# A change to a kernel

A Trainium2 kernel in raw Bass. Each change is traced through the code before it is run; then its result is given, and at the end why.

## The inputs

From the reference program:

~~~python
kernel_name = 'mk_seq_postln_d1_jaxref_r8_20e676'
_drawn_inputs = setup_inputs
def setup_inputs(seed: int=0):
    np.random.seed(seed)
    _w = jnp.asarray
    def _L0_attn_setup():
        import jax, jax.numpy as jnp
        import numpy as np
        N_HEAD = 32
        ROPE_BASE = 10000.0
        def _rope_cos_sin(T, n_elem, dtype):
            theta = 1.0 / ROPE_BASE ** (jnp.arange(0, n_elem, 2, dtype=dtype) / n_elem)
            seq_idx = jnp.arange(T, dtype=dtype)
            idx_theta = jnp.outer(seq_idx, theta)
            idx_theta2 = jnp.concatenate([idx_theta, idx_theta], axis=-1)
            return (jnp.cos(idx_theta2), jnp.sin(idx_theta2))
        def _apply_rope(x, cos, sin):
            d2 = x.shape[-1] // 2
            rot = jnp.concatenate([-x[..., d2:], x[..., :d2]], axis=-1)
            return x * cos + rot * sin
        key = jax.random.key(seed)
        k1, k2, k3, k4 = jax.random.split(key, 4)
        B, T, C = (1, 256, 512)
        s_in = 1.0 / np.sqrt(C)
        return {'x': jax.random.normal(k1, (B, T, C), jnp.float32), 'w_attn': jax.random.normal(k2, (3 * C, C), jnp.float32) * s_in, 'w_proj': jax.random.normal(k3, (C, C), jnp.float32) * s_in, 'adapter_wte': jax.random.normal(k4, (10, C), jnp.float32), 'gating': jnp.ones((1,), jnp.float32)}
    _L0_attn_in = _L0_attn_setup()
    def _L0_ffn_setup():
        import jax, jax.numpy as jnp
        import numpy as np
        TOP_K = 2
        SCALING = 32.0 / 64.0
        key = jax.random.key(seed)
        ks = jax.random.split(key, 6)
        Bsz, S, Din, Dout, R, E = (4, 256, 512, 512, 64, 16)
        x = jax.random.normal(ks[0], (Bsz, S, Din), dtype=jnp.float32)
        base_w = jax.random.normal(ks[1], (Dout, Din), dtype=jnp.float32) * 0.02
        base_b = jax.random.normal(ks[2], (Dout,), dtype=jnp.float32) * 0.02
        A = jax.random.normal(ks[3], (R, Din), dtype=jnp.float32) * (1.0 / np.sqrt(Din))
        B = jax.random.normal(ks[4], (E, Dout, R), dtype=jnp.float32) * 0.02
        router_w = jax.random.normal(ks[5], (E, Din), dtype=jnp.float32) * 0.02
        return {'x': x, 'base_w': base_w, 'base_b': base_b, 'A': A, 'B': B, 'router_w': router_w}
    _L0_ffn_in = _L0_ffn_setup()
    _d = {'L0_attn_x': _L0_attn_in['x'], 'L0_attn_w_attn': _L0_attn_in['w_attn'], 'L0_attn_w_proj': _L0_attn_in['w_proj'], 'L0_attn_adapter_wte': _L0_attn_in['adapter_wte'], 'L0_attn_gating': _L0_attn_in['gating'], 'L0_ffn_base_w': _L0_ffn_in['base_w'], 'L0_ffn_base_b': _L0_ffn_in['base_b'], 'L0_ffn_A': _L0_ffn_in['A'], 'L0_ffn_B': _L0_ffn_in['B'], 'L0_ffn_router_w': _L0_ffn_in['router_w']}
    _x0 = _d['L0_attn_x']
    _d['L0_attn_x'] = jax.random.normal(jax.random.fold_in(jax.random.key(seed), 1), (2, 1024, 512), dtype=_x0.dtype)
    del _x0
    return _d
def setup_inputs(seed=0):
    import zlib
    import numpy as np
    out = dict(_drawn_inputs(seed))
    spreads = {}
    factors = {'L0_ffn_base_b': 3.179}
    for name, (base, spread) in spreads.items():
        noise = np.random.default_rng([zlib.crc32(name.encode()), seed]).standard_normal(out[name].shape)
        drawn = base * np.exp(spread * noise) if base else spread * noise
        out[name] = jnp.asarray(drawn.astype(out[name].dtype))
    for name, factor in factors.items():
        out[name] = (out[name] * factor).astype(out[name].dtype)
    return out
~~~

## The kernel

This version passes the check below. Parts that the changes do not touch are left out, as marked.

~~~python
from contextlib import ExitStack
import concourse.bass as bass
from concourse import mybir
F32 = mybir.dt.float32
F32R = mybir.dt.float32r
I32 = mybir.dt.int32
ALU = mybir.AluOpType
ACT = mybir.ActivationFunctionType
AX = mybir.AxisListType
NB, T, C, H = 2, 1024, 512, 32
HD = C // H
J = 10
E, R = 16, 64
P = 128
CC = C // P
TT = 512
NTT = T // TT
BANK = 512
HG = 4
GB = H // HG
G = NB * GB
QT = T // P
PARTS = 2
TERMS = [(0, 0), (1, 0), (0, 1)]
KR = len(TERMS) * HD
KX = KR + 2
HALF = P // 2
NEG = -3.0e38
VW = 32
# ... lines 30 to 34 left out
MAX_BANKS = [
# ... lines 36 to 41 left out
    [(6, 0, 4)],
    [(7, 0, 4)],
# ... lines 44 to 79 stand in the diff
    return LAST_COPY_AT if g == G - 1 else COPY_AT
def norm_chunk(g):
    return LAST_NORM_CHUNK if g == G - 1 else NORM_CHUNK
SLOTS = NMX + 3
def place_slots():
    first, norm_at, calc_at, rows_at, slot, tiles = [], [], None, None, 0, 0
    for c in range(SCORE_BANKS):
        first.append(slot)
# ... lines 88 to 100 stand in the diff
def max_tile(slot):
    n = LEAD + slot - sum(a < slot for a in NORM_AT) - (ROWS_AT < slot)
    return 1 + n // NMX, n % NMX
def held(g, slot):
    if slot in NORM_AT:
        return g + NORM_OF[NORM_AT.index(slot)][0] >= 0
    return g + (1 if slot == ROWS_AT else max_tile(slot)[0]) < G
PRO = NMX + 1 + LEAD
USE0 = [PRO]
for _g in range(G):
    USE0.append(USE0[-1] + sum(held(_g, n) for n in range(SLOTS)))
MAX_TOTAL = USE0[G] + 1
def use_of(g, slot):
    return USE0[g] + sum(held(g, n) for n in range(slot))
def norm_use(g, i):
# ... lines 116 to 138 stand in the diff
CW = [("w_projT", 0), ("base_wT", 0), ("B_T", 0), ("B_T", CC)]
def runs(pick):
# ... lines 141 to 148 left out
LOADS = 2 * (len(runs(0)) + len(runs(1)))
SOFT_ORDER = [(0, 0), (1, 0), (0, 1), (2, 0), (1, 1), (3, 0), (2, 1), (3, 1)]
SOFT_STEPS = (1, 4)
SOFT_TILE = 4 * sum(SOFT_STEPS)
def soft_before(a_, part_):
    return sum(SOFT_STEPS[p_] for _, p_ in SOFT_ORDER[:SOFT_ORDER.index((a_, part_))])
def first_slots(c):
    return min(FIRST[c], max(0, 2 * ((c - LEAD_CHUNKS[-1] - 2) // 2)))
def drive_tiles(eng, step):
    for j in range(4):
        step(j, j % 2)
    with eng.Fori(0, NTC // 2 - 3) as i:
# ... lines 161 to 164 left out
def build(nc, d):
    with ExitStack() as ctx:
        def sem(name):
            return ctx.enter_context(nc.semaphore(name))
        def psum(name, cols, dt=F32):
            return ctx.enter_context(nc.psum_tensor(name, [P, cols], dt))
        def sb(stack, name, shape, dt=F32):
            return stack.enter_context(nc.sbuf_tensor(name, shape, dt))
# ... lines 173 to 177 left out
        mx = [sb(ctx, f"mx{i}", [P, 2, HG, QT]) for i in range(3)]
# ... lines 179 to 181 left out
        v_all = sb(ctx, "v_all", [P, G, QT, HG * HD])
# ... lines 183 to 211 left out
        bc = ctx.enter_context(ExitStack())
# ... lines 213 to 223 left out
        qs, ks = [None] * 3, [None] * 3
        for i in range(3):
            qs[i] = sb(bc, f"qs{i}", [P, 2, T], F32R)
            ks[i] = sb(bc, f"ks{i}", [P, 2, T], F32R)
        vb = [sb(bc, f"vb{i}", [P, QT, HG, VW]) for i in range(3)]
# ... lines 229 to 235 stand in the diff
            return (flat if flat.dtype == dt else flat.bitcast(dt))[:, i * C:(i + 1) * C]
        yth, ytl = ([rows_of(qs[2], 2 * n + i).rearrange("p (c n) -> p c n", c=CC) for i in range(2)] for n in range(2))
        gth, gtl = (ks[2][:, i].rearrange("p (c n) -> p c n", c=8) for i in range(2))
# ... lines 239 to 255 left out
        with ExitStack() as b:
            pt = [sb(b, f"pt{i}", [P, HG, BANK]) for i in range(PT_BUFS)]
# ... lines 258 to 267 left out
        def half(i, dt=None):
            return bank[i // 2][:, 512 * (i % 2):512 * (i % 2) + 512]
        def max_out(use):
            if use >= USE0[G - 1]:
                return half(X_BANK if use < USE0[G] else FF_BANK[1])
            if EARLY[1] <= use <= NMX:
# ... lines 274 to 279 stand in the diff
            return not isinstance(value, int) or value > 0
# ... lines 281 to 283 left out
        def S(name):
            if name not in s:
                s[name] = sem(name)
            return s[name]
# ... lines 288 to 308 left out
        def slot_of(g):
            return 2 * g % 3
        def issue_group(eng, g, slot, done):
            for dst, src, pick in ((qs[slot], q_parts, 0), (ks[slot], k_parts, 1)):
                heads = src[g * HG:(g + 1) * HG].rearrange("(r a) s d t -> a s d r t", a=2)
                for r, n, p0 in runs(pick):
                    for par in range(2):
                        r0 = HALF * par + HD * r
# ... lines 317 to 319 left out
        def _(sp):
# ... lines 321 to 354 left out
            def load_ones(slots, done):
                sp.wait_ge(S("ones_set"), 1)
                for i in slots:
                    for par in range(2):
                        r0 = HALF * par
                        sp.dma_start(ks[i][r0 + KR:r0 + KX].rearrange("s r (q t) -> s (r q) t", t=P).bitcast(F32),
                                     ones[:].bitcast(F32)).then_inc(S(done), 16)
            def store_max(g, use):
                sp.wait_ge(S("max_read"), reads_before(use) + 1)
                for par in range(2):
                    r0 = HALF * par
# ... lines 366 to 399 left out
                sp.dma_start(wst[n], d[name].rearrange("(c p) n -> p c n", p=P)[:, k0:k0 + CC]).then_inc(S(f"cw{n}_ld"), 16)
# ... lines 401 to 410 stand in the diff
                    sp.wait_ge(S("max_read"), reads_before(MAX_TOTAL))
                    sp.dma_start(ar_raw, d["arT"].rearrange("(c p) n -> p c n", p=P)).then_inc(S("ar_ld"), 16)
# ... lines 413 to 419 stand in the diff
                    store_max(g + 1, use_of(g, ROWS_AT))
# ... lines 421 to 425 left out
            def store_out(t, m):
                sp.wait_ge(S("out_built"), t + 1)
# ... lines 428 to 434 stand in the diff
                    load_xin(j + 1, 1 - m)
# ... lines 436 to 441 left out
        def _(gp):
            gp.nop().then_inc(S("y_added"), HEAD["y_added"])
            gp.memset(ones[:].bitcast(F32), 1.0).then_inc(S("ones_set"), 1)
            gp.nop().then_inc(S("part_low"), HEAD["part_low"])
            def remainder(tau, j):
                gp.wait_ge(S("part_high"), 4 * tau + j + 1)
                gp.tensor_tensor(part[j % 2][:, 1], rope[j % 2][:], part[j % 2][:, 0], ALU.subtract).then_inc(S("part_low"), 1)
# ... lines 449 to 455 stand in the diff
                                 rden[:, q0:q0 + nq].unsqueeze(3).to_broadcast([P, nq, HG, HD]), ALU.mult).then_inc(S("y_divided"), 1)
                gp.wait_ge(S("y_divided"), k + 1)
                ydst = y_all[:, g, q0:q0 + nq].rearrange("p q n -> p (q n)")
                gp.tensor_tensor(ydst, ydst, ynew[:, q0:q0 + nq].rearrange("p q h e -> p (q h e)"),
# ... lines 460 to 466 stand in the diff
            for tau in range(TILES):
                for j in range(NU):
                    remainder(tau, j)
            gp.wait_ge(S("unit_full"), HEAD["unit_full"] + NU * TILES)
            gp.wait_ge(S("value_read"), HEAD["value_read"] + NV * (TILES - 1))
            for i in range(3):
                gp.memset(vb[i][:, :, :, HD:HD + 1], 1.0).then_inc(S("v_set"), 1)
                gp.memset(vb[i][:, :, :, HD + 1:VW], 0.0).then_inc(S("v_set"), 1)
# ... lines 475 to 501 stand in the diff
                    if HG * (st - 1) < norm_chunk(g)[1] <= HG * st and g < G - 1:
                        normalise(g, 0)
                if g == G - 1:
# ... lines 505 to 511 stand in the diff
                    gp.wait_ge(S("out_built"), t - 1)
                if isinstance(t, int) and t == 0:
                    gp.wait_ge(S("bias_ld"), 16)
                gp.tensor_tensor(xb[m], x1[m], bias[:], ALU.add).then_inc(S("x1_biased"), 1)
            def expand(t, m):
                gp.wait_ge(S("combine"), t + 1)
                gp.wait_ge(S("hidden"), t + 1)
                if ahead(t - 1):
                    gp.wait_ge(S("g_transposed"), t - 1)
                gp.tensor_tensor(gbuf[m][:], comb[m][:].unsqueeze(2).to_broadcast([P, E, R]),
                                 hr[m][:].unsqueeze(1).to_broadcast([P, E, R]), ALU.mult).then_inc(S("g_built"), 1)
# ... lines 523 to 530 left out
        def _(act):
# ... lines 532 to 615 left out
                    to_groups(11, y_out(3))
# ... lines 617 to 623 stand in the diff
            def copy_out(g, i):
# ... lines 625 to 631 stand in the diff
                bb, qt = t >> 3, t & 7
                if not isinstance(t, int):
                    bb = nc.s_assert_within(bb, 0, NB - 1, skip_runtime_bounds_check_because="t < NB * QT")
# ... lines 635 to 637 left out
            def hi_x(t, m):
                act.wait_ge(S("x1_transposed"), t + 1)
                act.copy(x_parts(t, m)[0].rearrange("p c n -> p (c n)"), x_bank(t)).then_inc(S("x1_high"), 1)
# ... lines 641 to 647 left out
            def router_exp(t, m):
                act.wait_ge(S("router_neg_max"), t + 1)
                act.copy(hr[m][:], router_bank(t)[:, 0:R]).then_inc(S("hidden"), 1)
                act.activation(ex[m][:], router_bank(t)[:, R:R + E], ACT.Exp, bias=sm[:, 8 + 2 * m:9 + 2 * m], scale=1.0,
                               accum_out=sm[:, 9 + 2 * m:10 + 2 * m]).then_inc(S("router_exp"), 1)
# ... lines 653 to 661 stand in the diff
                            copy_out(g + back, i)
                    n, k = g * SCORE_BANKS + c, NS * g + st
# ... lines 664 to 674 left out
                    if g == G - 1 and c == ROUTER_EXP_AT:
                        router_exp(0, 0)
# ... lines 677 to 686 stand in the diff
                act.copy(WEIGHTS[3][0], wst[3]).then_inc(S("b_high"), 1)
# ... lines 688 to 694 stand in the diff
                    hi_x(1, 1)
# ... lines 696 to 710 left out
                if not sure and j == 3:
                    act.wait_ge(S("y_added"), HEAD["y_added"] + len(NORM) * G)
# ... lines 713 to 716 left out
        def _(ve):
# ... lines 718 to 792 left out
            def soft_scale(tau, a_):
                m, n = 4 * tau + a_, SOFT_TILE * tau + soft_before(a_, 1)
                ve.wait_ge(S("adapter_exp"), m + 1)
                ve.tensor_reduce(asum[:, 1], asb[a_ % 2][:], AX.X, ALU.add).then_inc(S("adapter_step"), 1)
# ... lines 797 to 799 left out
                ve.tensor_scalar(asum[:, 3], asum[:, 2], gate[:, 0:1], None, ALU.mult).then_inc(S("adapter_step"), 1)
                ve.wait_ge(S("adapter_step"), n + 3)
                ve.tensor_tensor(pa[a_][:], asb[a_ % 2][:], asum[:, 3].unsqueeze(2).to_broadcast([P, H, J]),
                                 ALU.mult).then_inc(S("adapter_step"), 1)
            def max_bank(g, w, use):
                pr, par, pieces = max_of(w)
# ... lines 806 to 811 stand in the diff
                    if k0 + nk == qt + 1:
                        last = ve.tensor_tensor_reduce(blk, blk, cmask[:, BANK - nk * P:], 1.0, NEG, ALU.add, ALU.max,
                                                       mx[m][:, 0, h, qt:qt + 1])
                    else:
                        last = ve.tensor_reduce(mx[m][:, 1, h, qt:qt + 1], blk, AX.X, ALU.max)
# ... lines 817 to 822 stand in the diff
                ve.wait_ge(S("max_joined"), g + 1)
                rows = mall[:].rearrange("p (a n) -> p a n", a=2)
                ve.tensor_scalar(mneg[:, :, 0], rows, -1.0, None, ALU.mult).then_inc(S("max_neg_high"), 1)
                ve.wait_ge(S("max_neg_high"), g + 1)
                ve.scalar_tensor_tensor(out=mneg[:, :, 1], in0=rows, scalar=-1.0, in1=mneg[:, :, 0],
                                        op0=ALU.mult, op1=ALU.subtract).then_inc(S("max_negated"), 1)
            def copy_rows(g, use):
                ve.wait_ge(S("max_full"), use + 1)
                ve.tensor_copy(mrow[g % 3][:], max_out(use)[0:2 * HG * QT, 0:P]
                               ).then_inc(S("max_read"), 1)
# ... lines 833 to 868 left out
            def invert(g, i):
                q0, nq = NORM[i]
                k = len(NORM) * g + i
# ... lines 872 to 878 stand in the diff
                for slot in range(SLOTS if g < G - 1 else 0):
                    if slot == CALC_AT and g + 1 < G:
                        max_rows(g + 1, use_of(g, slot))
# ... lines 882 to 888 stand in the diff
                    else:
                        n, w = max_tile(slot)
# ... lines 891 to 896 left out
            def split(n):
                ve.wait_ge(S(f"cw{n}_ld"), 16)
                ve.tensor_copy(WEIGHTS[n][0], wst[n]).then_inc(S("cweight_high"), 1)
                ve.wait_ge(S("cweight_high"), 1)
# ... lines 901 to 910 stand in the diff
                ve.wait_ge(S("b_high"), 1)
                ve.tensor_tensor(WEIGHTS[3][1], wst[3], WEIGHTS[3][0], ALU.subtract).then_inc(S("b_low"), 1)
            def hi_y(t, m):
                ve.wait_ge(S("y_transposed"), t + 1)
                ve.tensor_copy(yth[m].rearrange("p c n -> p (c n)"), half(Y_BANK)).then_inc(S("y_high"), 1)
# ... lines 916 to 983 left out
            def route(t, m):
# ... lines 985 to 1031 left out
                ve.tensor_scalar(comb[m][:], rt[:, 5], sm[:, 68:69], 0.5, ALU.mult, ALU.mult).then_inc(S("combine"), 1)
# ... lines 1033 to 1039 left out
            ve.wait_ge(S("score_full"), (G - 1) * SCORE_BANKS)
# ... lines 1041 to 1048 left out
            invert(G - 1, 0)
            first_b_high()
# ... lines 1051 to 1057 stand in the diff
                if not sure and j == NTC + 1:
                    lo_g(j - 2)
# ... lines 1060 to 1083 left out
        def _(pe):
# ... lines 1085 to 1155 left out
            def a_trans(tau, a_, w):
                out = v_use(tau, w)
                pe.wait_ge(S("adapter_step"), SOFT_TILE * tau + soft_before(a_, 1) + SOFT_STEPS[1])
                src = pa[a_][:].rearrange("p h j -> p (h j)")
# ... lines 1160 to 1168 left out
            def free_bank(use):
                if use >= USE0[G - 1]:
                    pe.wait_ge(S("max_read"), reads_before(MAX_TOTAL))
                    pe.wait_ge(S("out_copied"), NORM_USES.index(use))
                elif use < EARLY[1]:
                    if use >= 2:
                        pe.wait_ge(S("max_read"), use - 1)
                elif use < NMX + 1:
                    n = use - EARLY[1]
                    if n >= MAX_BUFS:
                        pe.wait_ge(S("max_read"), use - MAX_BUFS + 1)
                    elif LATE_BANKS[n] < 2:
                        pe.wait_ge(S("unit_read"), HEAD["unit_read"] + 4 * (NU * TILES - 1))
                elif use <= NMX + MAX_BUFS:
# ... lines 1183 to 1194 stand in the diff
                    pe.wait_ge(S("ones0_ld"), 16 * 2)
                if g == 1 and c == 0:
                    pe.wait_ge(S("ones_ld"), 16 * 4)
# ... lines 1198 to 1210 stand in the diff
                    col += nk * P
                last.then_inc(S("max_full"), 1)
            def group_max(g, w, use):
                if w == 0:
                    pe.wait_ge(S(f"qk{g % 3}"), 16 * LOADS * (g // 3 + 1))
# ... lines 1216 to 1218 left out
            def trans_rows(g, use):
# ... lines 1220 to 1223 left out
                pe.transpose(out[0:2 * HG * QT, 0:P], mneg[:].rearrange("p a s n -> p (a s n)").bitcast(F32),
                             ident[:]).then_inc(S("max_full"), 1)
            early = [0]
            def early_max():
                w = early[0]
                if w == 0:
                    pe.wait_ge(S("qk_early"), 16 * LOADS)
# ... lines 1231 to 1297 left out
            def trans_out(g, i):
                q0, nq = NORM[i]
# ... lines 1300 to 1302 left out
                out = free_bank(norm_use(g, i))
# ... lines 1304 to 1325 stand in the diff
                for c in range(SCORE_BANKS):
                    if g == 0 and c in LEAD_CHUNKS:
# ... lines 1328 to 1330 left out
                    for slot in range(slots[c], slots[c + 1]):
# ... lines 1332 to 1336 left out
                        elif slot == ROWS_AT:
# ... lines 1338 to 1344 stand in the diff
                        back, i = NORM_OF[norm_chunk(g).index(c)]
# ... lines 1346 to 1393 left out
            def ar(t, m, parts=range(CC)):
# ... lines 1395 to 1401 left out
                if isinstance(t, int) and t == 1:
                    pe.wait_ge(S("exp_done"), G * SCORE_BANKS)
# ... lines 1404 to 1410 left out
            def first_tiles(c):
                if c == X_AT:
                    t_x(0, 0)
                if c in ROUTER_AT:
                    half_ = ROUTER_AT.index(c)
# ... lines 1416 to 1418 left out
                for t in range(2):
                    if c == Y_AT[t]:
                        t_y(t, t)
                    if c in PROJ_AT[t]:
# ... lines 1423 to 1433 stand in the diff
                if ahead(t):
                    pe.wait_ge(S("g_low"), t)
                else:
                    pe.wait_ge(S("exp_done"), G * SCORE_BANKS)
# ... lines 1438 to 1441 left out
            def base(t, m):
                if ahead(t - 1):
                    pe.wait_ge(S("ff_summed"), t - 1)
                elif isinstance(t, int) and t == 0:
                    pe.wait_ge(S("y_copied"), len(NORM) * G)
                else:
                    pe.wait_ge(S("out_copied"), len(NORM) * G)
# ... lines 1449 to 1502 left out
def kernel(L0_attn_x, L0_attn_w_attn, L0_attn_w_proj, L0_attn_adapter_wte, L0_attn_gating, L0_ffn_base_w,
# ... lines 1504 to 1509 left out
    qk = w[:2 * C].reshape(2, 2, 16, 2, 8, C).transpose(0, 1, 3, 2, 4, 5).reshape(2 * C, C)
# ... lines 1511 to 1530 left out
~~~

## The check

Each version is built for the chip and then run in the instruction-level simulator with its race detector on. The run must end, and the outputs must be finite and agree with the reference within bounds. A version can fail by a data race, a semaphore race, a deadlock, NaN or inf, wrong values, a read of memory that it has not written, or a refusal by the build. The simulator fills memory that was never written with NaN and refuses most reads of bytes that still belong to an earlier tile.

## Change 1, to the kernel above

~~~diff
--- before.py
+++ after.py
@@ -44,36 +44,68 @@
     [(7, 4, 4)],
 ]
 NMB = len(MAX_BANKS)
+JOINED, EXCESS = 7, 8
+BANK_ORDER = [[2, 6, 0, 1, 4, EXCESS, 3, 5, JOINED], [0, EXCESS, 5, 3, 1, 2, JOINED, 6, 4]]
+EXCESS_FROM = 4
+EXCESS_LAG = 1
+EXCESS_AT = [3, 5, 10, 16]
+NEGATE_STEP = 5
 NMX = HG * NMB
 LEAD = 8
 ROWS_LAG = 2
 NORM_LAG = 3
 NORM = [(0, 4), (4, 4)]
-STEPS = [(0, 0), (0, 3), (0, 1), (0, 2)] + [(1, kb) for kb in (0, 7, 1, 6, 2, 5, 3, 4)]
-NS = len(STEPS)
-LAST_STEP = [max(n for n in range(NS) if STEPS[n][0] == hf) for hf in range(2)]
+def width(hf, kb):
+    return min(BANK, (hf + 1) * BANK - kb * P)
+def whole(hf, kb):
+    return [[(h, hf, kb, 0)] for h in range(HG)]
+def joint(hf, kb, kb2):
+    return [[(h, hf, kb, 0), (h, hf, kb2, width(hf, kb))] for h in range(HG)]
+def halves(*blocks):
+    return [[(h, hf, kb, 0), (h + 2, hf, kb, width(hf, kb))] for hf, kb in blocks for h in range(2)]
+TILE_STEPS = [whole(0, 0), halves((0, 2), (1, 6)), joint(0, 1, 3), whole(1, 0), joint(1, 5, 7), whole(1, 1),
+              whole(1, 4), whole(1, 2), whole(1, 3)]
+NS = len(TILE_STEPS)
 SCORE_BANKS = HG * NS
 SCORE_BUFS, MAX_BUFS, PT_BUFS = 3, 4, 6
-DIAGONAL = [n for n in range(NS) if STEPS[n][1] // 4 == STEPS[n][0]]
-def queries(st):
-    hf, kb = STEPS[st]
-    return max(hf * BANK, kb * P), (hf + 1) * BANK
-def width(st):
-    return queries(st)[1] - queries(st)[0]
+PLACE = {(hf, kb, h): (st, i, col) for st, chunks in enumerate(TILE_STEPS) for i, pieces in enumerate(chunks)
+         for h, hf, kb, col in pieces}
+assert all(sum(width(hf, kb) for _, hf, kb, _ in pieces) == BANK for chunks in TILE_STEPS for pieces in chunks)
+VALUE_STEPS = [(0, [0]), (0, [2]), (0, [1, 3]), (1, [0]), (1, [6]), (1, [5, 7]), (1, [1]), (1, [4]), (1, [2]), (1, [3])]
+NPV = len(VALUE_STEPS)
+LAST_VALUE = [max(i for i, (hf, _) in enumerate(VALUE_STEPS) if hf == half_) for half_ in range(2)]
+def tile_of(i):
+    hf, kbs = VALUE_STEPS[i]
+    return PLACE[hf, kbs[0], 0][0]
+def chunks_of(i):
+    hf, kbs = VALUE_STEPS[i]
+    return sorted({PLACE[hf, kb, h][1] for kb in kbs for h in range(HG)})
+def last_chunk(i):
+    return HG * tile_of(i) + chunks_of(i)[-1]
+READ_UP = [1 + max(i for i in range(NPV) if tile_of(i) == st) for st in range(NS)]
+LAST_OF_PT = [max(st for st in range(NS) if (NS * (G - 1) + st) % PT_BUFS == i) for i in range(PT_BUFS)]
+MASKED = sorted((i for i, (hf, kbs) in enumerate(VALUE_STEPS) if any(kb // 4 == hf for kb in kbs)), key=last_chunk)
 def max_of(w):
     pr, r = divmod(w, 2 * NMB)
-    return pr, r % 2, MAX_BANKS[r // 2]
-VALUES_AT = [13, 17, 19, 22, 26, 33, 37, 42, 44, 48, 51, 57]
-COPY_AT = [23, 58]
-PAIRS_AT = [0, 2, 6, 7, 11, 13, 16, 18, 22, 23, 26, 28, 31, 33, 37, 41, 42, 46]
-NORM_CHUNK = [30, 35]
+    return pr, 1 - r % 2, MAX_BANKS[BANK_ORDER[pr][r // 2]]
+def bank_of(w):
+    pr, r = divmod(w, 2 * NMB)
+    return BANK_ORDER[pr][r // 2]
+def excess(g, w):
+    return g >= EXCESS_FROM and bank_of(w) == EXCESS
+def joined(g, w):
+    return g >= EXCESS_FROM and bank_of(w) == JOINED
+VALUES_AT = [9, 12, 17, 20, 22, 27, 30, 34, 38, 42]
+COPY_AT = [18, 43]
+MAX_AT = [1, 2, 2, 4, 5, 6, 6, 7, 9, 9, 9, 11, 11, 11, 12, 14, 14, 16, 17, 17, 17, 19, 20, 22, 22, 23, 25, 26, 26, 27, 31, 31, 31, 33, 33, 35]
+NORM_CHUNK = [15, 31]
 NORM_OF = [(-1, 1), (0, 0)]
-assert all(a < b for a, b in zip(VALUES_AT, VALUES_AT[1:])) and VALUES_AT[-1] - SCORE_BANKS < VALUES_AT[0]
-assert COPY_AT[0] + SCORE_BUFS <= VALUES_AT[LAST_STEP[0] + 1]
-assert COPY_AT[1] - SCORE_BANKS + SCORE_BUFS <= VALUES_AT[0] and COPY_AT[0] < SCORE_BANKS <= COPY_AT[1]
-LAST_VALUES_AT = [15, 21, 27, 31, 36, 39, 41, 42, 45, 48, 49, 50]
-LAST_COPY_AT = [32, 58]
-LAST_NORM_CHUNK = [13, 39]
+assert all(a <= b for a, b in zip(VALUES_AT, VALUES_AT[1:])) and VALUES_AT[-1] - SCORE_BANKS < VALUES_AT[0]
+assert COPY_AT[0] < VALUES_AT[LAST_VALUE[0] + 1]
+assert COPY_AT[1] - SCORE_BANKS < VALUES_AT[0] and COPY_AT[0] < SCORE_BANKS <= COPY_AT[1]
+LAST_VALUES_AT = [11, 14, 20, 23, 27, 29, 31, 33, 36, 37]
+LAST_COPY_AT = [24, 44]
+LAST_NORM_CHUNK = [10, 29]
 def values_at(g):
     return LAST_VALUES_AT if g == G - 1 else VALUES_AT
 def copy_at(g):
@@ -88,13 +120,13 @@
         if c in NORM_CHUNK:
             norm_at.append(slot)
             slot += 1
-        for _ in range(PAIRS_AT.count(c)):
+        for _ in range(MAX_AT.count(c)):
             if tiles == NMX - LEAD:
                 calc_at = slot
             if tiles == NMX - LEAD + ROWS_LAG:
                 rows_at = slot
                 slot += 1
-            slot, tiles = slot + 2, tiles + 2
+            slot, tiles = slot + 1, tiles + 1
     assert slot == SLOTS and tiles == NMX
     return first + [SLOTS], norm_at, calc_at, rows_at
 FIRST, NORM_AT, CALC_AT, ROWS_AT = place_slots()
@@ -116,23 +148,37 @@
     if i == 0:
         return use_of(g, NORM_AT[1])
     return use_of(g + 1, NORM_AT[0]) if g + 1 < G else USE0[G]
+def slots_with(kind, g):
+    return [n for n in range(SLOTS) if n != ROWS_AT and n not in NORM_AT and held(g, n) and kind(g + max_tile(n)[0], max_tile(n)[1])]
+EXCESS_USES = [use_of(_g, n) for _g in range(G) for n in slots_with(excess, _g)]
+EXCESS_CHUNK = {n: EXCESS_LAG + max(c for c in range(SCORE_BANKS) if FIRST[c] <= n) for n in slots_with(excess, EXCESS_FROM)}
+assert len(EXCESS_CHUNK) == HG and all(max_tile(n)[0] == 1 for n in EXCESS_CHUNK)
 NORM_USES = [norm_use(_g, i) for _g in range(G) for i in range(len(NORM))]
 def reads_before(use):
-    return use - sum(n < use for n in NORM_USES)
+    return use - sum(n < use for n in NORM_USES) - sum(n < use for n in EXCESS_USES)
+def excess_before(g):
+    return sum(len(slots_with(excess, n)) for n in range(min(g, G)))
+def joins_read(g):
+    return reads_before(use_of(g, slots_with(joined, g)[-1])) + 1
+def head_of(w):
+    pr, par, _ = max_of(w)
+    return 2 * par + pr
+EXCESS_HEADS = [head_of(max_tile(n)[1]) for n in slots_with(excess, EXCESS_FROM)]
 NTC = NB * QT
 EARLY = (14, 20)
 EARLY_AT = [[(1, 1), (1, 3), (2, 1), (2, 2), (3, 0), (3, 1), (3, 3)], [(1, 1), (1, 2), (1, 3)]]
 LATE_ROTATE = (22, 26)
 LATE_BANKS = [6, 7, 0, 1]
-KEEP_CHUNKS = [3, 5, 8, 11]
-KEEP_PAIRS = [23, 28]
+KEEP_CHUNKS = [2, 4, 6, 8]
+KEEP_MAXIMA = [17, 22]
 LEAD_FIRST = 3
 LEAD_CHUNKS = [2]
-Y_AT = [0, 7]
-PROJ_AT = [(6, 12, 19, 20), (25, 29, 33, 35)]
-X_AT, ROUTER_AT, Y2_AT = 34, (40, 42), 44
-HIGH_X_AT, ROUTER_EXP_AT, TILE_Y_AT, HIGH_Y_AT = 34, 47, 38, 45
-SPLIT_GROUP = G - 4
+Y_AT = [0, 5]
+PROJ_AT = [(4, 9, 14, 15), (19, 22, 25, 26)]
+X_AT, ROUTER_AT, Y2_AT = 26, (30, 32), 33
+HIGH_X_AT, ROUTER_EXP_AT, TILE_Y_AT, HIGH_Y_AT = 26, 35, 29, 34
+SPLIT_GROUPS = [7, 9, 11, 13]
+SPLIT_STEP = 7
 Y_BANK, PROJ_BANK, X_BANK, ROUTER_BANK, FF_BANK = 3, 4, 5, 2, (7, 6)
 LAST_EXPANDED = 6
 WARM_UP = 6
@@ -229,7 +275,8 @@
         yts = sb(bc, "yts", [P, T])
         rden = sb(bc, "rden", [P, QT, HG])
         ynew = sb(bc, "ynew", [P, QT, HG, HD])
-        yrow = [sb(bc, f"yrow{i}", [P, BANK]) for i in range(len(NORM))]
+        yrow = [sb(bc, f"yrow{i}", [P, 4, HG, HD + 1]) for i in range(len(NORM))]
+        nq = sb(bc, "nq", [P, 2, P], F32R)
         def rows_of(buf, i, dt=F32R):
             dims = "p a t" if len(buf.shape) == 3 else "p a b c"
             flat = buf[:].rearrange(f"{dims} -> p ({dims[2:]})")
@@ -274,6 +321,8 @@
                 return half(LATE_BANKS[(use - EARLY[1]) % MAX_BUFS])
             return half(6 + use % 2) if use < EARLY[1] else half(SCORE_BUFS + use % MAX_BUFS)
         values_out = half(SCORE_BUFS + MAX_BUFS)
+        def excess_buf(g, h):
+            return v_all[:, g + 1 - HG + h].rearrange("p q n -> p (q n)")
         block = ctx.enter_context(nc.Block())
         s = {}
         def ahead(value):
@@ -401,10 +450,11 @@
             def sp_group(g):
                 if g + 2 < G:
                     load_group(g + 2)
-                if g == SPLIT_GROUP - 1:
-                    sp.wait_ge(S("v_built"), GB)
+                if g == SPLIT_GROUPS[0]:
+                    sp.wait_ge(S("max_read"), joins_read(6))
                     load_weight(0)
                 if g == G - 2:
+                    sp.wait_ge(S("max_read"), joins_read(10))
                     load_weight(1)
                     sp.dma_start(rev[:], d["rev"]).then_inc(S("rev_ld"), 16)
                 if g == G - 1:
@@ -413,7 +463,7 @@
                     sp.wait_ge(S("v_built"), G)
                     for n in (2, 3):
                         load_weight(n)
-                    sp.wait_ge(S("pv_done"), (G - 1) * NS)
+                    sp.wait_ge(S("pv_done"), (G - 1) * NPV)
                     load_xin(0, 0)
                     load_xin(1, 1)
                 if g + 1 < G:
@@ -428,7 +478,7 @@
                 sp.dma_start(o_d[bass.ds(t * P, P), :], outb[m][:]).then_inc(S(f"ost{m}"), 16)
             for g in range(G):
                 sp_group(g)
-            sp.wait_ge(S("pv_done"), NS * G)
+            sp.wait_ge(S("pv_done"), NPV * G)
             sp.dma_start(bias[:], d["base_b"].partition_broadcast(P)).then_inc(S("bias_ld"), 16)
             def sp_c(j, m):
                 if not isinstance(j, int) or 1 <= j < NTC - 1:
@@ -449,7 +499,7 @@
             def normalise(g, i):
                 q0, nq = NORM[i]
                 k = len(NORM) * g + i
-                src = yrow[i][:, 0:nq * P].rearrange("p (q h e) -> p q h e", q=nq, h=HG)
+                src = yrow[i]
                 gp.wait_ge(S("den_inverted"), k + 1)
                 gp.wait_ge(S("y_added"), HEAD["y_added"] + k)
                 gp.tensor_tensor(ynew[:, q0:q0 + nq], src[:, :, :, 0:HD],
@@ -460,7 +510,7 @@
                                  ALU.add).then_inc(S("y_added"), 1)
             def build_v(g):
                 if g >= 3:
-                    gp.wait_ge(S("pv_done"), NS * (g - 2))
+                    gp.wait_ge(S("pv_done"), NPV * (g - 2))
                 gp.wait_ge(S("v_set"), 6)
                 gp.tensor_copy(vb[g % 3][:, :, :, 0:HD], v_all[:, g].rearrange("p q (h e) -> p q h e", e=HD)
                                ).then_inc(S("v_built"), 1)
@@ -475,27 +525,55 @@
             build_v(0)
             gp.wait_ge(S("part_low"), HEAD["part_low"] + 4 * TILES)
             def tile_y(t):
-                gp.wait_ge(S("pv_done"), (G - 2) * NS)
+                gp.wait_ge(S("pv_done"), (G - 2) * NPV)
                 gp.wait_ge(S("y_added"), HEAD["y_added"] + len(NORM) * GB)
                 gp.tensor_copy(ytile[t].rearrange("p (g n) -> p g n", g=GB), y_all[:, 0:GB, t, :]).then_inc(S("y_tile"), 1)
+            def negate_q(g):
+                gp.wait_ge(S(f"qk{(g + 1) % 3}"), 16 * LOADS * ((g + 1) // 3 + 1))
+                gp.wait_ge(S("excess_copied"), excess_before(g))
+                gp.wait_ge(S("diag_masked"), len(MASKED) * (g - 1) + sum(tile_of(i) < NEGATE_STEP for i in MASKED))
+                for par in range(2):
+                    r0 = HALF * par
+                    gp.tensor_scalar(nq[r0:r0 + KR], qs[slot_of(g + 1)][r0:r0 + KR, :, T - P:].bitcast(F32), -1.0, None, ALU.mult
+                                     ).then_inc(S("q_negated"), 1)
+                    gp.wait_ge(S("q_negated"), 2 * (g + 1 - EXCESS_FROM) + par + 1)
+            def mask_excess(g, i):
+                blk = excess_buf(g, EXCESS_HEADS[i])[:, BANK - P:]
+                gp.wait_ge(S("excess_copied"), excess_before(g) + i + 1)
+                gp.affine_select(out=blk, in_=blk, compare_op=ALU.is_ge, fill=0.0, base=0,
+                                 pattern=[[-1, P]], channel_multiplier=1).then_inc(S("excess_masked"), 1)
             def split_proj(c_):
                 gp.wait_ge(S("cw0_ld"), 16)
                 gp.tensor_copy(wph[:, c_], wst[0][:, c_]).then_inc(S("wp_high"), 1)
                 gp.wait_ge(S("wp_high"), c_ + 1)
                 gp.tensor_tensor(wpl[:, c_], wst[0][:, c_], wph[:, c_], ALU.subtract).then_inc(S("wp_low"), 1)
+            def mask_diagonal(g, i):
+                hf, kbs = VALUE_STEPS[i]
+                chunks = chunks_of(i)
+                buf = pt[(NS * g + tile_of(i)) % PT_BUFS][:, chunks[0]:chunks[-1] + 1]
+                gp.wait_ge(S("exp_done"), g * SCORE_BANKS + last_chunk(i) + 1)
+                cols = sorted({PLACE[hf, kb, h][2] for kb in kbs for h in range(HG)})
+                for col in cols:
+                    blk = buf[:, :, col:col + P]
+                    last = gp.affine_select(out=blk, in_=blk, compare_op=ALU.is_ge, fill=0.0, base=0,
+                                            pattern=[[0, len(chunks)], [1, P]], channel_multiplier=-1)
+                last.then_inc(S("diag_masked"), 1)
             def gp_group(g):
                 if g == G - 2:
                     tile_y(0)
                     tile_y(1)
                 for st in range(NS):
-                    if g == SPLIT_GROUP and 1 <= st <= CC:
-                        split_proj(st - 1)
-                    if st in DIAGONAL:
-                        gp.wait_ge(S("exp_done"), g * SCORE_BANKS + HG * (st + 1))
-                        blk = pt[(NS * g + st) % PT_BUFS][:, :, 0:P]
-                        gp.affine_select(out=blk, in_=blk, compare_op=ALU.is_ge, fill=0.0, base=0,
-                                         pattern=[[0, HG], [1, P]], channel_multiplier=-1).then_inc(S("diag_masked"), 1)
-                    if st == LAST_STEP[0] and g + 1 < G:
+                    if g in SPLIT_GROUPS and st == SPLIT_STEP:
+                        split_proj(SPLIT_GROUPS.index(g))
+                    for i in range(len(slots_with(excess, g))):
+                        if EXCESS_AT[i] // HG == st:
+                            mask_excess(g, i)
+                    if st == NEGATE_STEP and g + 1 < G and slots_with(excess, g + 1):
+                        negate_q(g + 1)
+                    for i in MASKED:
+                        if tile_of(i) == st:
+                            mask_diagonal(g, i)
+                    if st == tile_of(LAST_VALUE[0]) and g + 1 < G:
                         build_v(g + 1)
                     if HG * (st - 1) < norm_chunk(g)[0] <= HG * st and g > 0:
                         normalise(g - 1, 1)
@@ -505,7 +583,7 @@
                     normalise(g, 0)
             for g in range(G):
                 gp_group(g)
-            gp.wait_ge(S("pv_done"), NS * G)
+            gp.wait_ge(S("pv_done"), NPV * G)
             def add_bias(t, m):
                 gp.wait_ge(S("x1_built"), t + 1)
                 if ahead(t - 1):
@@ -617,7 +695,7 @@
             act.wait_ge(S("part_high"), 4 * TILES)
             act.wait_ge(S("value_full"), NV * TILES)
             def evac_y(g, i):
-                act.wait_ge(S("pv_done"), NS * g + LAST_STEP[i] + 1)
+                act.wait_ge(S("pv_done"), NPV * g + LAST_VALUE[i] + 1)
                 if g > 0:
                     act.wait_ge(S("max_full"), norm_use(g - 1, i) + 1)
                 act.copy(yts[:, i * BANK:(i + 1) * BANK], values_out).then_inc(S("y_copied"), 1)
@@ -625,7 +703,8 @@
                 act.wait_ge(S("max_full"), norm_use(g, i) + 1)
                 if g > 0:
                     act.wait_ge(S("y_divided"), len(NORM) * (g - 1) + i + 1)
-                act.copy(yrow[i][:], max_out(norm_use(g, i))).then_inc(S("out_copied"), 1)
+                act.copy(yrow[i][:].rearrange("p q h e -> p (q h) e"),
+                         max_out(norm_use(g, i)).rearrange("p (q e) -> p q e", e=VW)[:, :, 0:HD + 1]).then_inc(S("out_copied"), 1)
             def tile_y(t, m):
                 if ahead(t - 1):
                     act.wait_ge(S("y_transposed"), t - 1)
@@ -653,9 +732,20 @@
             def hi_y(t, m):
                 act.wait_ge(S("y_transposed"), t + 1)
                 act.copy(yth[m].rearrange("p c n -> p (c n)"), half(Y_BANK)).then_inc(S("y_high"), 1)
+            def copy_excess(g, i):
+                use = use_of(g, slots_with(excess, g)[i])
+                if i == 0:
+                    act.wait_ge(S("v_built"), g + 1)
+                    if slots_with(joined, g - 1):
+                        act.wait_ge(S("max_read"), joins_read(g - 1))
+                act.wait_ge(S("max_full"), use + 1)
+                act.activation(excess_buf(g, EXCESS_HEADS[i]), max_out(use), ACT.Relu).then_inc(S("excess_copied"), 1)
             def act_group(g):
                 for c in range(SCORE_BANKS):
                     st, h = divmod(c, HG)
+                    for i, slot in enumerate(slots_with(excess, g)):
+                        if EXCESS_CHUNK[slot] == c:
+                            copy_excess(g, i)
                     if c in norm_chunk(g):
                         back, i = NORM_OF[norm_chunk(g).index(c)]
                         if g + back >= 0:
@@ -677,10 +767,10 @@
                     if g == G - 1 and c == HIGH_Y_AT:
                         hi_y(2, 0)
                     if h == 0 and k >= PT_BUFS:
-                        act.wait_ge(S("pv_done"), k - PT_BUFS + 1)
+                        act.wait_ge(S("pv_done"), NPV * ((k - PT_BUFS) // NS) + READ_UP[(k - PT_BUFS) % NS])
                     act.wait_ge(S("score_full"), n + 1)
-                    act.activation(pt[k % PT_BUFS][:, h, 0:width(st)], half(n % SCORE_BUFS)[:, 0:width(st)],
-                                   ACT.Exp, scale=float(HD) ** -0.5).then_inc(S("exp_done"), 1)
+                    act.activation(pt[k % PT_BUFS][:, h], half(n % SCORE_BUFS), ACT.Exp,
+                                   scale=float(HD) ** -0.5).then_inc(S("exp_done"), 1)
             def high_b():
                 act.wait_ge(S("cw3_ld"), 16)
                 act.wait_ge(S("score_full"), G * SCORE_BANKS)
@@ -688,7 +778,7 @@
             for g in range(G):
                 act_group(g)
             evac_y(G - 1, 1)
-            act.wait_ge(S("pv_done"), NS * G)
+            act.wait_ge(S("pv_done"), NPV * G)
             def act_c(j, m):
                 sure = not isinstance(j, int)
                 if not sure and j == 1:
@@ -806,6 +896,12 @@
                 h = 2 * par + pr
                 ve.wait_ge(S("max_full"), use + 1)
                 src, m = max_out(use), g % 3
+                if joined(g, w):
+                    i = EXCESS_HEADS.index(h)
+                    ve.wait_ge(S("excess_masked"), excess_before(g - 1) + i + 1)
+                    ve.tensor_tensor_reduce(src, src, excess_buf(g - 1, h), 1.0, NEG, ALU.add, ALU.max,
+                                            mx[m][:, 1, h, QT - 1:QT]).then_inc(S("max_read"), 1)
+                    return
                 col, last = 0, None
                 for qt, k0, nk in pieces:
                     blk = src[:, col:col + nk * P]
@@ -817,6 +913,8 @@
                     col += nk * P
                 last.then_inc(S("max_read"), 1)
             def max_rows(g, use):
+                if EXCESS_FROM <= g:
+                    ve.wait_ge(S("slot_cleared"), min(g + 1 - EXCESS_FROM, 3))
                 ve.wait_ge(S("max_read"), reads_before(use))
                 ve.tensor_reduce(mall[:], mx[g % 3][:].rearrange("p s h q -> p (h q) s"), AX.X, ALU.max
                                  ).then_inc(S("max_joined"), 1)
@@ -872,7 +970,7 @@
                 ve.wait_ge(S("out_copied"), k + 1)
                 if g > 0:
                     ve.wait_ge(S("y_divided"), k - len(NORM) + 1)
-                src = yrow[i][:, 0:nq * P].rearrange("p (q h e) -> p q h e", q=nq, h=HG)
+                src = yrow[i]
                 ve.reciprocal(rden[:, q0:q0 + nq], src[:, :, :, HD:HD + 1].rearrange("p q h e -> p q (h e)")
                               ).then_inc(S("den_inverted"), 1)
             def ve_group(g):
@@ -882,7 +980,10 @@
                     if slot - NORM_LAG in NORM_AT and held(g, slot - NORM_LAG):
                         back, i = NORM_OF[NORM_AT.index(slot - NORM_LAG)]
                         invert(g + back, i)
-                    if slot in NORM_AT or not held(g, slot):
+                    if slot == SLOTS - 1 and EXCESS_FROM - 3 <= g < EXCESS_FROM:
+                        ve.wait_ge(S("max_joined"), g + 1)
+                        ve.memset(mx[g % 3][:, 0, :, QT - 1], NEG).then_inc(S("slot_cleared"), 1)
+                    if slot in NORM_AT or not held(g, slot) or slot in slots_with(excess, g):
                         continue
                     if slot == ROWS_AT:
                         copy_rows(g + 1, use_of(g, slot))
@@ -901,10 +1002,10 @@
                 ve.tensor_tensor(WEIGHTS[n][1], wst[n], WEIGHTS[n][0], ALU.subtract).then_inc(S("cweight_low"), 1)
             def first_b_high():
                 ve.wait_ge(S("cw2_ld"), 16)
-                ve.wait_ge(S("pv_done"), (G - 1) * NS + 7)
+                ve.wait_ge(S("pv_done"), (G - 1) * NPV + READ_UP[LAST_OF_PT[0]])
                 ve.tensor_copy(WEIGHTS[2][0], wst[2]).then_inc(S("first_b_high"), 1)
             def first_b_low():
-                ve.wait_ge(S("pv_done"), (G - 1) * NS + 8)
+                ve.wait_ge(S("pv_done"), (G - 1) * NPV + READ_UP[LAST_OF_PT[1]])
                 ve.wait_ge(S("first_b_high"), 1)
                 ve.tensor_tensor(WEIGHTS[2][1], wst[2], WEIGHTS[2][0], ALU.subtract).then_inc(S("b_low"), 1)
             def low_b():
@@ -1051,7 +1152,7 @@
             first_b_low()
             lo_y(2, 0)
             route(0, 0)
-            ve.wait_ge(S("pv_done"), G * NS)
+            ve.wait_ge(S("pv_done"), G * NPV)
             ve.wait_ge(S("rev_ld"), 16)
             def ve_c(j, m):
                 sure = not isinstance(j, int)
@@ -1183,12 +1284,13 @@
                     pe.wait_ge(S("max_read"), NMX - 1 if (use % MAX_BUFS) != 3 else NMX + 1)
                 elif use - MAX_BUFS in NORM_USES:
                     pe.wait_ge(S("out_copied"), NORM_USES.index(use - MAX_BUFS) + 1)
+                elif use - MAX_BUFS in EXCESS_USES:
+                    pe.wait_ge(S("excess_copied"), EXCESS_USES.index(use - MAX_BUFS) + 1)
                 else:
                     pe.wait_ge(S("max_read"), reads_before(use - MAX_BUFS) + 1)
                 return max_out(use)
             def score(g, c):
-                st, h = divmod(c, HG)
-                (_, kb), (q0, q1) = STEPS[st], queries(st)
+                st, i = divmod(c, HG)
                 if c == 0:
                     pe.wait_ge(S(f"mrow{g % 3}"), 32 * (g // 3 + 1))
                 if g == 0 and c == 0:
@@ -1198,13 +1300,21 @@
                 n = g * SCORE_BANKS + c
                 if n >= SCORE_BUFS:
                     pe.wait_ge(S("exp_done"), n + 1 - SCORE_BUFS)
-                r0 = HALF * (h % 2)
-                pe.matmul(half(n % SCORE_BUFS)[:, 0:q1 - q0], ks[slot_of(g)][r0:r0 + KX, h // 2, kb * P:(kb + 1) * P],
-                          qs[slot_of(g)][r0:r0 + KX, h // 2, q0:q1], start=True, stop=True).then_inc(S("score_full"), 1)
+                for h, hf, kb, col in TILE_STEPS[st][i]:
+                    r0, n_ = HALF * (h % 2), width(hf, kb)
+                    last = pe.matmul(half(n % SCORE_BUFS)[:, col:col + n_], ks[slot_of(g)][r0:r0 + KX, h // 2, kb * P:(kb + 1) * P],
+                                     qs[slot_of(g)][r0:r0 + KX, h // 2, (hf + 1) * BANK - n_:(hf + 1) * BANK], start=True, stop=True)
+                last.then_inc(S("score_full"), 1)
             def max_scores(g, w, use, slot):
                 pr, par, pieces = max_of(w)
                 r0 = HALF * par
                 out, col = free_bank(use), 0
+                if excess(g, w):
+                    pe.wait_ge(S("q_negated"), 2 * (g + 1 - EXCESS_FROM))
+                    pe.matmul(out, qs[slot][r0:r0 + KR, pr, T - P:], ks[slot][r0:r0 + KR, pr, BANK:], start=True, stop=False)
+                    pe.matmul(out, nq[r0:r0 + KR, pr], ks[slot][r0:r0 + KR, pr, 0:BANK], start=False, stop=True
+                              ).then_inc(S("max_full"), 1)
+                    return
                 for qt, k0, nk in pieces:
                     last = pe.matmul(out[:, col:col + nk * P], qs[slot][r0:r0 + KR, pr, qt * P:(qt + 1) * P],
                                      ks[slot][r0:r0 + KR, pr, k0 * P:(k0 + nk) * P], start=True, stop=True)
@@ -1304,22 +1414,25 @@
                 for q in range(nq):
                     last = pe.transpose(out[:, q * P:(q + 1) * P], yts[:, (q0 + q) * P:(q0 + q + 1) * P], ident[:])
                 last.then_inc(S("max_full"), 1)
-            def weighted(g, st):
-                (hf, kb), (q0, q1) = STEPS[st], queries(st)
-                if st == 0:
+            def weighted(g, i):
+                hf, kbs = VALUE_STEPS[i]
+                if i == 0:
                     pe.wait_ge(S("v_built"), g + 1)
-                if st == 0 and g > 0:
+                if i == 0 and g > 0:
                     pe.wait_ge(S("y_copied"), 2 * g)
-                if st == LAST_STEP[0] + 1:
+                if i == LAST_VALUE[0] + 1:
                     pe.wait_ge(S("y_copied"), 2 * g + 1)
-                if st in DIAGONAL:
-                    pe.wait_ge(S("diag_masked"), 8 * g + DIAGONAL.index(st) + 1)
+                if i in MASKED:
+                    pe.wait_ge(S("diag_masked"), len(MASKED) * g + MASKED.index(i) + 1)
                 else:
-                    pe.wait_ge(S("exp_done"), g * SCORE_BANKS + HG * (st + 1))
-                src = pt[(NS * g + st) % PT_BUFS]
-                for h in range(HG):
-                    last = pe.matmul(values_out[VW * h:VW * h + VW, q0 - hf * BANK:], vb[g % 3][:, kb, h, :],
-                                     src[:, h, 0:q1 - q0], start=(kb == 0), stop=(st == LAST_STEP[hf]))
+                    pe.wait_ge(S("exp_done"), g * SCORE_BANKS + last_chunk(i) + 1)
+                for kb in kbs:
+                    for h in range(HG):
+                        st, n, col = PLACE[hf, kb, h]
+                        n_ = width(hf, kb)
+                        last = pe.matmul(values_out[VW * h:VW * h + VW, BANK - n_:], vb[g % 3][:, kb, h, :],
+                                         pt[(NS * g + st) % PT_BUFS][:, n, col:col + n_],
+                                         start=(kb == 0), stop=(i == LAST_VALUE[hf] and kb == kbs[-1]))
                 last.then_inc(S("pv_done"), 1)
             def pe_group(g):
                 slots = FIRST if g else [first_slots(c) for c in range(SCORE_BANKS)] + [SLOTS]
@@ -1338,7 +1451,7 @@
                             trans_rows(g + 1, use_of(g, slot))
                         else:
                             n, w = max_tile(slot)
-                            if g == 0 and c in KEEP_PAIRS and slot == slots[c]:
+                            if g == 0 and c in KEEP_MAXIMA and slot == slots[c]:
                                 keep_on(free_bank(use_of(g, slot)), 2 * P)
                             group_max(g + n, w, use_of(g, slot))
                     if g == G - 1 and c in norm_chunk(g):
@@ -1423,11 +1536,11 @@
                         proj(t, t, [PROJ_AT[t].index(c)])
             for g in range(G):
                 pe_group(g)
-            for st in range(NS):
-                if st == NS - 1:
+            for i in range(NPV):
+                if i == NPV - 1:
                     t_x(1, 1)
-                if values_at(G - 1)[st] >= SCORE_BANKS:
-                    weighted(G - 1, st)
+                if values_at(G - 1)[i] >= SCORE_BANKS:
+                    weighted(G - 1, i)
             proj(2, 0)
             def t_g(t, m):
                 pe.wait_ge(S("g_built"), t + 1)
~~~

### Trace

1. Hunks in order.
- Constants: `JOINED`/`EXCESS`, `BANK_ORDER`, packed `TILE_STEPS` (NS 12 to 9, `SCORE_BANKS` 48 to 36), `VALUE_STEPS` (NPV = 10), and the schedules `VALUES_AT`, `COPY_AT`, `MAX_AT`, `NORM_CHUNK`, `LAST_*`.
- `place_slots`: single tiles instead of pairs.
- `slots_with`, `EXCESS_USES`, `reads_before`, `joins_read`.
- Schedule constants: `KEEP_*`, `Y_AT`, `PROJ_AT`, `SPLIT_GROUPS`.
- Buffers: `yrow` becomes [P,4,HG,17], `nq` is new, `excess_buf` lies over `v_all`.
- SP: weight loads wait on `joins_read`; `pv_done` counts use NPV.
- Pool: `negate_q`, `mask_excess`, `mask_diagonal`, spread `split_proj`.
- ACT: compact `copy_out`, `copy_excess`, full-width exp.
- VE: joined maxima, `slot_cleared`, `invert`, tail waits.
- PE: `free_bank`, `score`, `max_scores`, `weighted`, `KEEP_MAXIMA`.

2. Tiles. The widths are 512, 384, 256, 128 for hf=0, kb 0..3, and 512 five times, then 384, 256, 128 for hf=1. Each chunk sums to 512, which the assert demands, so `act.activation(pt[k % PT_BUFS][:, h], half(n % SCORE_BUFS), ...)` reads only written columns. Two `start=True` matmuls share a bank in `score`; the Trainium skill's PSUM page says the start flag clears bits, not data. Each piece is a complete sum on its own columns, so nothing is lost.

3. The `pt` ring. READ_UP is [1,5,3,4,6,7,8,9,10]. Is a buffer refilled before both its readers finish? Tile 1 is read by steps 1 and 4, and tile 7 waits for `pv_done` 10g+5, which covers both. Step 4 is issued at chunk 22, before tile 7's first exp at 28. In the next group, exp chunk 16 needs tile 7, whose step 8 is issued at 38−36 = 2. This order holds.

4. Masks. MASKED sorts by last chunk (3,5,7,11,19,27) to [0,1,4,2,5,7]. The Pool visits st 0:{0}, 1:{1,4}, 2:{2}, 4:{5}, 6:{7}, the same order. Step 2 waits for index 3 plus one, and step 4 for index 2 plus one. The counts agree.

5. Excess algebra. Bank 8 holds q·k_high − q·k_low, Relu is applied, masked places become 0, and the joined bank adds q·k_low. The maximum is thus max(low, high) where allowed. Excess w are 10, 11, 20, 21 with heads [2,0,3,1]; joined w are 16, 17, 30, 31 with the same heads. `excess_masked` indices match. `tensor_tensor_reduce(src, src, excess_buf(...))` has one PSUM input and one SBUF input, which is legal on VectorE.

6. Excess storage. Slot group g uses v_all[g−3..g]. `copy_excess` waits for `v_built` g+1 and for `joins_read(g - 1)`, so neither live V rows nor the earlier excess are overwritten. The other mx column is set to NEG in groups 1..3 after `max_joined`, and `max_rows(4)` waits for `slot_cleared` 1. `nq` is rewritten only after `excess_copied` reaches `excess_before(g)`, which follows the matmuls that read it. First use: target 4 waits for `q_negated` 2, produced in group 2 at st 5. These close.

7. `yrow`: PSUM viewed as [P,16,32], first 17 columns, copied into [P,16,17]; `normalise` and `invert` index [P,4,4,17]. Shapes agree.

8. Slots. Run `place_slots`. MAX_AT has 8 entries through chunk 7, 17 through 14, 18 through 16, 30 through 27, then 31 three times, 33 twice, 35 once: 36. NORM_CHUNK is [15, 31]. The first norm slot is 17. On entering chunk 31 there are 30 tiles plus one norm, so FIRST[31] = 31 and NORM_AT[1] = 31; ROWS_AT is 32.

9. Group 0 does not use FIRST directly: `slots = FIRST if g else [first_slots(c) ...] + [SLOTS]`. `first_slots` is unchanged: min(FIRST[c], max(0, 2*((c−4)//2))) with LEAD_CHUNKS = [2]. For c = 31 this gives min(31, 26) = 26; c = 32: 28; c = 33: 28; c = 34: 30; c = 35: 30; end: 39. Does PE still issue slot 31 when ACT expects it? `range(slots[c], slots[c+1])` puts slot 31 in chunk 35 of group 0, with slots 30..38.

10. ACT's side in group 0. `if c in norm_chunk(g)` at c = 31 gives NORM_OF[1] = (0, 0); g+back = 0 ≥ 0, so `copy_out(0, 0)` is issued. It waits `max_full` ≥ norm_use(0,0)+1, where norm_use(0,0) = use_of(0, NORM_AT[1]). That use is held in group 0, and its increment is the last transpose of `trans_out`, on PE at slot 31, chunk 35. The call stands above the exp of the same chunk, so exp(31) stays behind it and `exp_done` stops at 31.

11. PE's side. Before chunk 35 it must issue score(0,34): n = 34, `pe.wait_ge(S("exp_done"), n + 1 - SCORE_BUFS)` = 32. The count is 31. PE therefore halts at score(34); slot 31 lies after it whichever way slots and scores are ordered inside a chunk. ACT waits for PE's transpose, and PE waits for ACT's exp(31). Could another increment fill `max_full`? The count is one per use in PE order, and uses past slot 31 come later still. The cycle closes.

12. Comparison with the old numbers: the pairs up to chunk 34 gave 28 tiles plus one norm, so the norm slot was 29 at chunk 35. There the cap was 30, min(29, 30) = 29, and PE issued it in the very chunk where ACT copied. Moving the norm to chunk 31 and slot 31 while the cap still grows one slot per chunk breaks that match. Groups 1 to 14 use FIRST and do match.

13. Remaining places. LAST_COPY_AT[0] = 24 lies after LAST_VALUES_AT[3] = 23; if score(23) precedes `weighted` in its chunk, ACT still reaches chunk 24. That order is in left-out lines. wst[0] is loaded after joins_read(6), which frees v_all[3]; the left-out aliasing is not judged.

14. Weighing: the data paths, counts and reuse of v_all check out where printed. The wait cycle in group 0 depends on no timing and comes before any excess tile is used. The forecast is that the kernel stops with ACT at `copy_out(0, 0)` and PE at score(0, 34).

Verdict before the run: it deadlocks (chance of passing: 5 in 100).

### Result

The version deadlocked.

~~~text
DeadlockException: Deadlock detected!
simulate(): machine quiescent with 39 timeline(s) still parked — deadlock:
  core 0 I-1543: parked on SemWait { wait: SyncWait { sync_type: semaphore, id: 174, ant_name: Some("max_full"), wait_mode: sem_ge_imm, wait_value: Some(76), wait_reg: None }, receive_overhead_ns: 8 }
  core 0 I-221: parked on SemWait { wait: SyncWait { sync_type: semaphore, id: 126, ant_name: Some("max_read"), wait_mode: sem_ge_imm, wait_value: Some(76), wait_reg: None }, receive_overhead_ns: 0 }
  core 0 I-3839: parked on SemWait { wait: SyncWait { sync_type: semaphore, id: 174, ant_name: Some("max_full"), wait_mode: sem_ge_imm, wait_value: Some(75), wait_reg: None }, receive_overhead_ns: 7 }
[cut]
~~~

## Trying a fix

Steps 9 to 11 found it. The cut message's `max_full` 76 is `copy_out(0, 0)`, use 75; 75 is VE's slot 30, use 74; `max_read` 76 is `store_max(1, 76)`. Uncapping `first_slots` after the norm chunk cures it; `LAST_COPY_AT[0]`, likely exposed to the same slip, moves to 23.

~~~diff
--- before.py
+++ after.py
@@ -105,5 +105,5 @@
 assert COPY_AT[1] - SCORE_BANKS < VALUES_AT[0] and COPY_AT[0] < SCORE_BANKS <= COPY_AT[1]
 LAST_VALUES_AT = [11, 14, 20, 23, 27, 29, 31, 33, 36, 37]
-LAST_COPY_AT = [24, 44]
+LAST_COPY_AT = [23, 44]
 LAST_NORM_CHUNK = [10, 29]
 def values_at(g):
@@ -200,5 +200,5 @@
     return sum(SOFT_STEPS[p_] for _, p_ in SOFT_ORDER[:SOFT_ORDER.index((a_, part_))])
 def first_slots(c):
-    return min(FIRST[c], max(0, 2 * ((c - LEAD_CHUNKS[-1] - 2) // 2)))
+    return FIRST[c] if c > NORM_CHUNK[1] else min(FIRST[c], max(0, 2 * ((c - LEAD_CHUNKS[-1] - 2) // 2)))
 def drive_tiles(eng, step):
     for j in range(4):
~~~

Chunk 31 of group 0 now issues slots 26 to 35, so slot 31's transpose precedes `score(0, 34)`. Slot 35 reuses the bank of use 75 and waits for `copy_out(0, 0)`, which needs only exp(30). At chunk 23 the last `evac_y` needs step 2, issued at 20. Use numbers stay as they were. The main risk is a fault in the excess or joined path, which groups after 2 reach for the first time. Chance of passing: 73 in 100.

The patched version passed the check.

The run confirms the cure of the `copy_out(0, 0)` cycle; no chip ran it. It gives up spreading group 0's late slots, bunching 26 to 35 in chunk 31. Nothing printed shows that `LAST_COPY_AT[0]` had to move to 23: the order that decides it is left out. "needs only exp(30)": it also needs `max_full` 76. "the last `evac_y`": `evac_y(G - 1, 1)` follows. "groups after 2": `negate_q` already runs in group 2, and the `slot_cleared` memset in group 1.

## Why change 1 failed

An engine cannot pass an unmet wait, so in group 0 the transpose at slot 31 must precede PE's first wait on the exp behind `copy_out`. Before the change the cap and `NORM_CHUNK` agreed: the norm slot was 29 at chunk 35, under a cap of 30. A chip would hang likewise (not run); the Trainium skill lists unsatisfiable waits among causes of hangs.

The trace in hindsight. The forecast of a deadlock was right. Steps 9 to 11 decided it, and the recount agrees. Step 13 rested on left-out order for "LAST_COPY_AT[0] = 24 lies after LAST_VALUES_AT[3] = 23"; the patched version moves that copy to 23, so its pass does not settle the doubt. It does settle, in the simulator, the `wst[0]` aliasing that step 13 left unjudged.

To carry over. When a schedule changes the slot of a producer or the chunk of its consumer, recompute any separate first-trip cap on the issuing engine. Check that the slot is issued before the producer's first wait on work that the consumer does only after its own wait for that slot; waits on the consumer's earlier work do no harm.
